# A change to a kernel

A Trainium2 kernel in raw Bass. Each change is traced through the code before it is run; then its result is given, and at the end why.

## The inputs

From the reference program:

~~~python
kernel_name = 'mk_xattn_ffn_d1_seqx_r8_1ece05'
~~~

The reference program's inputs, by name, type and shape:

~~~text
x: float32 [16, 256, 128]
ctx_768: float32 [16, 64, 96]
L0_xattn_Wq: float32 [128, 128]
L0_xattn_bq: float32 [128]
L0_xattn_Wk: float32 [96, 128]
L0_xattn_bk: float32 [128]
L0_xattn_Wv: float32 [96, 128]
L0_xattn_bv: float32 [128]
L0_xattn_Wo: float32 [128, 128]
L0_xattn_bo: float32 [128]
L0_ffn_gate_w: float32 [64, 128]
L0_ffn_gate_bias: float32 [64]
L0_ffn_eg_w: float32 [64, 64, 128]
L0_ffn_eu_w: float32 [64, 64, 128]
L0_ffn_ed_w: float32 [64, 128, 64]
L0_ffn_sg_w: float32 [128, 128]
L0_ffn_su_w: float32 [128, 128]
L0_ffn_sd_w: float32 [128, 128]
~~~

## The kernel

This version passes the check below. Parts that the changes do not touch are left out, as marked.

~~~python
from contextlib import ExitStack
import numpy as np
import concourse.bass as bass
from concourse import mybir
F32 = mybir.dt.float32
BF16 = mybir.dt.bfloat16
I32 = mybir.dt.int32
U32 = mybir.dt.uint32
ALU = mybir.AluOpType
ACT = mybir.ActivationFunctionType
AX = mybir.AxisListType
P = 128
B = 16
TPB = 2
TOK = TPB * P
KV = 64
D = 128
DC = 96
NH = 16
DH = D // NH
HP = NH // 2
VW = 32
RG = 4
HR = NH // RG
CHUNK = 2 * TOK
E = 64
INTER = 64
G = 8
TOPK = 6
QUAD = 4
SLOTS = 4
PAGES = E + B * TOK * TOPK // P
NQ = PAGES // QUAD
CODE, EXPERT, WEIGHT = D, D + 1, D + 2
PC = D + 3
FILL = B * TOK * TOPK // P // B
# ... lines 37 to 39 left out
NO_CODE = 1000000
SCALE = 1.0 / float(np.sqrt(DH))
# ... lines 42 to 51 stand in the diff
            return ctx.enter_context(nc.sbuf_tensor(name, shape, dt))
        def ps(name, cols):
            return ctx.enter_context(nc.psum_tensor(name, [P, cols], F32))
        def sem(name):
            return ctx.enter_context(nc.semaphore(name))
        bank_s = ps("bank_s", RG * CHUNK)
        bank_q = ps("bank_q", 512)
        bank_o = ps("bank_o", 512)
        bank_r = ps("bank_r", 512)
# ... lines 61 to 70 left out
        xb = sb("xb", [P, B * TPB, D])
        ident = sb("ident", [P, P])
        before = sb("before", [P, P])
        before_h = sb("before_h", [P, P], BF16)
        ones_h = sb("ones_h", [P, P], BF16)
        head_mask = sb("head_mask", [P, NH])
        mask_r = sb("mask_r", [P, HR])
        pick = sb("pick", [P, HR, KV])
        iota_e = sb("iota_e", [P, E])
        zeros = sb("zeros", [P, E])
# ... lines 81 to 84 left out
        bq_s = sb("bq_s", [D, 1])
        bqs_s = sb("bqs_s", [D, 1])
        bk_s = sb("bk_s", [D, 1])
        bv_s = sb("bv_s", [D, 1])
        bv_rep = sb("bv_rep", [D, P])
        bo_s = sb("bo_s", [P, D])
        bias_s = sb("bias_s", [P, D])
# ... lines 92 to 98 stand in the diff
        raw_w = sb("raw_w", [P, 6, P])
        st1 = sb("st1", [P, TPB, 6])
# ... lines 101 to 113 stand in the diff
        minus_max_t = sb("minus_max_t", [P, TOK])
        p_t = sb("p_t", [P, RG, CHUNK])
# ... lines 116 to 119 left out
        xn2 = [sb(f"xn2_{i}", [P, TPB, D]) for i in range(2)]
        x2_t = sb("x2_t", [P, TOK])
        sig = sb("sig", [P, TPB, E])
        score = sb("score", [P, TPB, E])
# ... lines 124 to 128 left out
        top = sb("top", [P, TPB, 8])
        top_at = sb("top_at", [P, TPB, 8], U32)
# ... lines 131 to 153 stand in the diff
        digits = sb("digits", [1, QUAD])
        expert_i = [sb(f"expert_i{j}", [1, 1], I32) for j in range(SLOTS)]
        y_s = [sb(f"y_s{j}", [P, QUAD, D]) for j in range(SLOTS)]
        pxt = [sb(f"pxt{j}", [P, QUAD * P]) for j in range(2)]
        s_act = sb("s_act", [P, QUAD, INTER])
        h_s = [sb(f"h_s{j}", [P, QUAD, INTER]) for j in range(2)]
# ... lines 160 to 166 left out
        x_first, x_rest, const_in, gate_in = sem("x_first"), sem("x_rest"), sem("const_in"), sem("gate_in")
        ctx_in, raw_in, prefilled = sem("ctx_in"), sem("raw_in"), sem("prefilled")
        values_zeroed = sem("values_zeroed")
        silu_loaded = sem("silu_loaded")
        zeroed, made, halved, empty_ready = sem("zeroed"), sem("made"), sem("halved"), sem("empty_ready")
# ... lines 172 to 191 stand in the diff
        pxt_done, pxt_ready, gu_done, act_ready, h_ready = sem("pxt_done"), sem("pxt_ready"), sem("gu_done"), sem("act_ready"), sem("h_ready")
        ht_done, ht_ready, y_done, y_ready = sem("ht_done"), sem("ht_ready"), sem("y_done"), sem("y_ready")
        sh_gate, sh_silu, sh_up, sh_ready, sh_done, sh_added = (sem("sh_gate"), sem("sh_silu"), sem("sh_up"), sem("sh_ready"),
                                                                sem("sh_done"), sem("sh_added"))
        ys_in = [sem(f"ys_in{j}") for j in range(SLOTS)]
        empty_zeroed, added, summed, out_done = sem("empty_zeroed"), sem("added"), sem("summed"), sem("out_done")
# ... lines 198 to 209 left out
        def stages(b):
            return 0 <= b + 2 < B, b + 1 < B, 0 <= b < B, 1 <= b <= B, 2 <= b <= B + 1, 3 <= b
        def phase1(body):
            for b in range(-1, 4):
                body(b, b % 2)
            return range(4, B - 4, 2), range(B - 4, B + 3)
        block = ctx.enter_context(nc.Block())
        @block.sync
        def _(sp):
# ... lines 219 to 248 left out
            sp.dma_start(raw_w[:, 4, :], sd).then_inc(raw_in, 16)
            sp.wait_ge(empty_ready, 1)
# ... lines 251 to 256 left out
            for b in range(4, B - 1):
                load_batch(b)
                prefill(b + 4)
            sp.wait_ge(wd_done, B)
# ... lines 261 to 268 stand in the diff
                    if not first:
                        sp.wait_ge(code_ready, q - SLOTS + 1)
                    sp.dma_start(pg[j][:, :, :], quad_v[bass.ds(q, 1), :, :, :].rearrange(
# ... lines 272 to 275 left out
            for j in range(SLOTS):
                sp.wait_ge(y_out[j], 16 * QUAD * NQ // SLOTS)
            sp.wait_ge(gu_done, NQ)
            def load_results(i, first):
                for j in range(SLOTS):
                    n = i * SLOTS + j
                    if not first:
                        sp.wait_ge(summed, n - SLOTS + 1)
                    sp.dma_start(ys[j], ys_v[:, bass.ds(n * 2, 2), :, :]).then_inc(ys_in[j], 16)
            load_results(0, True)
            for i in range(1, B // SLOTS):
                load_results(i, False)
            sp.wait_ge(out_done, 16 * B)
        @block.gpsimd
        def _(pool):
            pool.memset(ident[:, :], 0.0).then_inc(zeroed, 1)
# ... lines 292 to 298 stand in the diff
            pool.wait_ge(zeroed, 3)
            pool.affine_select(out=ident[:, :], in_=ident[:, :], compare_op=ALU.not_equal, fill=1.0, base=0,
                               pattern=[[-1, P]], channel_multiplier=1).then_inc(made, 1)
            pool.affine_select(out=before[:, :], in_=before[:, :], compare_op=ALU.is_ge, fill=0.0, base=-1,
                               pattern=[[1, P]], channel_multiplier=-1).then_inc(made, 1)
            pool.affine_select(out=head_mask[:, :], in_=head_mask[:, :], compare_op=ALU.is_ge, fill=0.0, base=0,
                               pattern=[[-DH, NH]], channel_multiplier=1).then_inc(halved, 1)
            pool.wait_ge(halved, 1)
            pool.affine_select(out=head_mask[:, :], in_=head_mask[:, :], compare_op=ALU.is_ge, fill=0.0, base=DH - 1,
# ... lines 308 to 380 stand in the diff
                    pool.wait_ge(code_ready, q + 1)
                    pool.wait_ge(y_ready, q + 1)
                    for g in range(QUAD):
                        pool.indirect_dma_start(out=results[:, :], out_offset=bass.IndirectOffsetOnAxis(
                            ap=codes[j][:, g:g + 1], axis=0), in_=y_s[j][:, g, :], in_offset=None,
                            bounds_check=B * TOK * TOPK - 1, oob_is_err=False).then_inc(y_out[j], 16)
# ... lines 387 to 389 left out
        def _(act):
            def copy(dst, src):
                return act.activation(dst, src, ACT.Copy)
            def transposed_x(n):
                act.wait_ge(xt_done, n + 1)
                copy(xn_t[:, :], bank_q[:, 0:TOK]).then_inc(xts_ready, 1)
# ... lines 396 to 403 stand in the diff
                copy(x_all[:, bass.ds(n * TOK, TOK)], bank_r[:, 0:TOK]).then_inc(x2t_ready, 1)
            def transposed_max(b):
                act.wait_ge(mxt_done, b + 1)
                copy(minus_max_t[:, :], bank_s[:, RG * CHUNK - TOK:]).then_inc(mxt_ready, 1)
            def exps(b):
                if b > 0:
                    act.wait_ge(pv_done, b)
                for c in range(RG):
                    act.wait_ge(chunk_done, RG * b + c + 1)
                    act.activation(p_t[:, c, :], chunk[c], ACT.Exp).then_inc(p_ready, 1)
# ... lines 414 to 423 stand in the diff
                for h in range(2):
                    rows = slice(h * KV, (h + 1) * KV)
# ... lines 426 to 443 stand in the diff
                     bank_w[:, :].rearrange("p (u e i) -> p u e i", u=2, e=4)).then_inc(wgu_ready, 1)
            def down_weights(w):
                act.wait_ge(wd_done, w + 2)
                for a in range(2):
                    copy(w_d[:, bass.ds(4 * w, 4), :].rearrange("p (j a) h -> p j a h", a=2)[:, :, a, :],
                         bank_w[a * INTER:(a + 1) * INTER, 0:2 * P].rearrange("p (j h) -> p j h", j=2)).then_inc(wd_ready, 1)
            def body(b, side):
# ... lines 451 to 469 stand in the diff
                    copy(o_t[:, :], bank_o[:, 0:TOK]).then_inc(ot_ready, 1)
# ... lines 471 to 487 stand in the diff
            copy(sg_t[:, :], bank_w[:, 0:P]).then_inc(wgu_ready, 1)
            copy(su_t[:, :], bank_w[:, P:2 * P]).then_inc(wgu_ready, 1)
            act.wait_ge(wd_done, 1)
            copy(sd_t[:, :], bank_w[:, 0:P]).then_inc(wd_ready, 2)
            loop, last = phase1(body)
# ... lines 493 to 500 left out
            def page_result(i, j, first):
# ... lines 502 to 505 left out
                for g in range(QUAD):
                    scaled = act.activation(y_s[j][:, g, :], bank_o[:, g * D:(g + 1) * D], ACT.Identity,
                                            scale=scales[j][:, g:g + 1])
# ... lines 509 to 540 left out
        def _(dve):
# ... lines 542 to 559 left out
            def aggregate(st, mv, mv_done):
                for t in range(TPB):
                    dve.bn_aggr(mv[:, t, :], st[:, t, :]).then_inc(mv_done, 1)
# ... lines 563 to 566 left out
            def routing(n, fillers):
                at = {}
                def chained(name, ins):
                    at[name] = len(at) + 1
                    ins.then_inc(route, 1)
                def after(name):
                    dve.wait_ge(route, n * ROUTE_STEPS + at[name])
# ... lines 574 to 589 stand in the diff
                after("groups")
                filler()
                for t in range(TPB):
                    chained(("top_groups", t), dve.max(grp_top[:, t, :], grp[:, t, :]))
                filler()
# ... lines 595 to 616 left out
                after(("chosen", 1))
                dve.tensor_scalar(chosen[:, :, :], msk_rep[:, :, 0:E], TAKEN, None, ALU.is_lt).then_inc(chosen_ready, 1)
                after("divisor")
                chained("factor", dve.reciprocal(wsum[:, :], wsum[:, :]))
                after("factor")
# ... lines 622 to 677 stand in the diff
                dve.reciprocal(rsum[:, :].rearrange("p (a v) -> p a v", v=2), pv[:, :, :, DH]).then_inc(rsum_done, 1)
            def divide_by_sum(b):
                dve.wait_ge(rsum_done, b + 1)
                dve.tensor_tensor(o_s[:, :, :].rearrange("p (a v) d -> p a v d", v=2), pv[:, :, :, 0:DH],
                                  rsum[:, :].rearrange("p (a v) -> p a v", v=2).unsqueeze(3).to_broadcast([P, TPB * HP, 2, DH]),
                                  ALU.mult).then_inc(o_ready, 1)
            def add_attention(b):
                dve.wait_ge(wo_done, b + 1)
                xt = xb[:, bass.ds(TPB * b, TPB), :]
                dve.tensor_tensor(xt, bank_o[:, TOK:2 * TOK].rearrange("p (t h) -> p t h", h=D), xt, ALU.add).then_inc(x2_done, 1)
            def residual_stats(n):
                for t in range(TPB):
                    stats(n, t, st2, st2_done)
            def first_stats(n, t):
# ... lines 692 to 697 stand in the diff
                    dve.wait_ge(scores_done, b + 1)
                    for j in range(TPB):
                        maxima(b, j)
                if s3:
# ... lines 702 to 730 stand in the diff
                    step()
            dve.wait_ge(x_first, 16)
            for t in range(TPB):
# ... lines 734 to 742 stand in the diff
            dve.wait_ge(values_zeroed, 2)
            for i in range(2):
                dve.memset(v_s[i][0:KV, :, DH:DH + 1], 1.0)
                dve.memset(v_s[i][KV:P, :, 2 * DH + 1:2 * DH + 2], 1.0)
            dve.wait_ge(x_rest, 16)
            dve.wait_ge(mv1_done, TPB)
            for t in range(TPB):
                stats(1, t, st1, st1_done)
            loop, last = phase1(body)
# ... lines 752 to 811 left out
        def _(pe):
            def transposes(outs, ins, done):
                for o, i in zip(outs, ins):
                    k = i.shape[0]
                    last = pe.transpose(o, i, ident[0:k, 0:k])
                last.then_inc(done, 1)
            def mm(dst, w, v):
                return pe.matmul(dst, w, v, start=True, stop=True)
# ... lines 820 to 826 left out
            def project(n):
# ... lines 828 to 830 left out
                mm(bank_q[:, TOK + KV:TOK + KV + D], ctx_t[:, :], wv_s[:, :]).then_inc(qkv_done, 1)
            def transpose_x2(n, side):
                pe.wait_ge(xn2_ready, TPB * (n + 1))
                pe.wait_ge(ranks_ready, n)
                transposes([bank_r[:, t * P:(t + 1) * P] for t in range(TPB)], [xn2[side][:, t, :] for t in range(TPB)], x2t_done)
            def logits(n):
                pe.wait_ge(x2t_ready, 2 * (n + 1))
                for t in range(TPB):
                    last = mm(bank_r[:, TOK + t * E:TOK + (t + 1) * E], x2_t[:, t * P:(t + 1) * P], gw_t[:, :])
# ... lines 840 to 848 stand in the diff
                transposes([bank_w[:, i * P:(i + 1) * P] for i in range(len(slots))], [raw_w[:, s, :] for s in slots], wgu_done)
            def down_weights(w):
                pe.wait_ge(wgu_ready, w + 2)
# ... lines 852 to 858 stand in the diff
                    for r in range(RG):
                        rows = slice(r * VW, (r + 1) * VW)
                        last = mm(chunk[r][:, j * TOK:(j + 1) * TOK], q_t[b % 2][rows, j * P:(j + 1) * P], k_exp[b % 2][rows, :])
                last.then_inc(scores_done, 1)
# ... lines 863 to 885 left out
            def values(b):
                pe.wait_ge(p_ready, RG * (b + 1))
                for a in range(HP):
                    j, half = a % RG, a // RG
                    last = mm(bank_o[j * VW:(j + 1) * VW, half * TOK:(half + 1) * TOK], v_s[b % 2][:, a, :],
                              p_t[:, a // 2, (a % 2) * TOK:(a % 2 + 1) * TOK])
                last.then_inc(pv_done, 1)
            def transpose_back(b):
                pe.wait_ge(raw_ready, b + 1)
                transposes([bank_o[:, i * P:(i + 1) * P] for i in range(2 * TPB)],
                           [o_raw[:, i % 2, (i // 2) * P:(i // 2 + 1) * P] for i in range(2 * TPB)], back_done)
            def body(b, side):
                s0, s1, s2, so, s3, s4 = stages(b)
                if s1:
                    transpose_x(b + 1)
                if so:
                    pe.wait_ge(vblk_ready, 2 * b)
# ... lines 903 to 918 stand in the diff
                if so:
                    pe.wait_ge(o_ready, b)
                    o_flat = o_s[:, :, :].rearrange("p h d -> p (h d)")
                    transposes([bank_o[:, t * P:(t + 1) * P] for t in range(TPB)],
                               [o_flat[:, t * P:(t + 1) * P] for t in range(TPB)], ot_done)
                if s1:
                    scores(b + 1)
                if so:
                    pe.wait_ge(ot_ready, b)
                    for t in range(TPB):
                        y = bank_o[:, TOK + t * D:TOK + (t + 1) * D]
                        pe.matmul(y, ident[:, :], bias_s[:, :], start=True, stop=False)
                        last = pe.matmul(y, o_t[:, t * P:(t + 1) * P], wo_s[:, :], start=False, stop=True)
                    last.then_inc(wo_done, 1)
                if s2:
                    gate_up_weights(b + 1, (0, 1, 2, 3))
                    down_weights(b + 1)
# ... lines 936 to 945 left out
            loop, last = phase1(body)
# ... lines 947 to 959 left out
            def gate_up(q, j, e):
                pe.wait_ge(pxt_ready, q + 1)
                for g in range(QUAD):
                    last = mm(gu_ps[j % 2][:, g * P:(g + 1) * P], pxt[j % 2][:, g * P:(g + 1) * P],
# ... lines 964 to 971 left out
            def down(q, j, e, first):
# ... lines 973 to 975 left out
                for g in range(QUAD):
                    last = mm(bank_o[:, g * D:(g + 1) * D], h_t[j % 2][:, g, :],
# ... lines 978 to 1033 left out
    args.append(nc.dram_tensor("pages", (PAGES * P, PC), F32, kind="Internal").ap())
# ... lines 1035 to 1037 left out
~~~

## The check

Each version is built for the chip and then run in the instruction-level simulator with its race detector on. The run must end, and the outputs must be finite and agree with the reference within bounds. A version can fail by a data race, a semaphore race, a deadlock, NaN or inf, wrong values, a read of memory that it has not written, or a refusal by the build. The simulator fills memory that was never written with NaN and refuses most reads of bytes that still belong to an earlier tile.

## Change 1, to the kernel above

~~~diff
--- before.py
+++ after.py
@@ -42,10 +42,10 @@
 EPS = 1e-5
 BIG = 3.0e38
 TAKEN = -1.0e38
-ROUTE_STEPS = 20
-PLACE_STEPS = 21
+ROUTE_STEPS = 18
+PLACE_STEPS = 30
 NCONST = 9
-MADE = 12
+MADE = 13
 def build(nc, x, ctx_rows, wq, bq, wk, bk, wv, bv, wo, bo, gate_w, gate_bias, eg, eu, ed, sg, su, sd, out, pages, results):
     with ExitStack() as ctx:
         def sb(name, shape, dt=F32):
@@ -92,7 +92,8 @@
         gw_t = sb("gw_t", [D, E])
         gw_raw = sb("gw_raw", [E, D])
         gb_s = sb("gb_s", [P, E])
-        eps_s = sb("eps_s", [P, 2 * TPB])
+        gb_half = sb("gb_half", [P, E])
+        bkm_s = sb("bkm_s", [P, HR])
         minus_half = sb("minus_half", [P, 2 * TPB])
         empty = sb("empty", [P, FILL, PC])
         ctx_s = sb("ctx_s", [P, DC])
@@ -101,13 +102,13 @@
         mv = sb("mv", [P, 2 * TPB, 2])
         mv1, mv2 = mv[:, 0:TPB, :], mv[:, TPB:, :]
         ve = sb("ve", [P, 2 * TPB])
+        nmr = [sb(f"nmr{i}", [P, 2 * TPB]) for i in range(2)]
         rstd = [sb(f"rstd{i}", [P, 2 * TPB]) for i in range(2)]
         st2 = sb("st2", [P, TPB, 6])
         xn = sb("xn", [P, TPB, D])
         xn_t = sb("xn_t", [P, TOK])
         ctx_t = sb("ctx_t", [DC, P])
         q_t = [sb(f"q_t{i}", [P, TOK]) for i in range(2)]
-        k_t = sb("k_t", [P, KV])
         k_exp = [sb(f"k_exp{i}", [P, HR * KV]) for i in range(2)]
         v_s = [sb(f"v_s{i}", [P, HP, VW]) for i in range(2)]
         minus_max = sb("minus_max", [P, TPB, P])
@@ -131,23 +132,27 @@
         wsum = sb("wsum", [P, TPB])
         weight = sb("weight", [P, TPB, TOPK])
         chosen = sb("chosen", [P, TPB, E], BF16)
-        ranks = sb("ranks", [P, 2, TPB, E])
+        ranks = sb("ranks", [P, TPB + 1, E])
         fill = sb("fill", [P, E])
         base2 = sb("base2", [P, E])
         next_page = [sb(f"next_page{t}", [P, E]) for t in range(TPB)]
-        rank = sb("rank", [P, E])
+        rank = sb("rank", [P, TPB, E])
         filled_to = sb("filled_to", [P, E])
+        full = sb("full", [P, E])
         opens = sb("opens", [P, E])
+        first = sb("first", [P, E])
         jump = sb("jump", [P, E])
-        jumped = sb("jumped", [P, E])
-        row = sb("row", [P, E])
+        jumped = sb("jumped", [P, TPB, E])
+        row = sb("row", [P, TPB, E])
         move = sb("move", [P, E])
         picked = sb("picked", [P, TOPK, E])
-        expert_f = [sb(f"expert_f{t}", [P, TOPK]) for t in range(TPB)]
-        place = [sb(f"place{t}", [P, TOPK]) for t in range(TPB)]
-        place_i = [sb(f"place_i{t}", [P, TOPK], I32) for t in range(TPB)]
-        payload = [sb(f"payload{t}", [P, TOPK, PC]) for t in range(TPB)]
-        pg = [sb(f"pg{j}", [P, QUAD, PC]) for j in range(SLOTS)]
+        expert_f = sb("expert_f", [P, TPB, TOPK])
+        place = sb("place", [P, TPB, TOPK])
+        place_i = [[sb(f"place_i{i}_{t}", [P, TOPK], I32) for t in range(TPB)] for i in range(2)]
+        pg_all = sb("pg", [P, SLOTS * QUAD, PC])
+        pg = [pg_all[:, j * QUAD:(j + 1) * QUAD, :] for j in range(SLOTS)]
+        payload = [buf.rearrange("p (t k) c -> p t k c", t=TPB)
+                   for buf in (sb("payload", [P, TPB * TOPK, PC])[:, :, :], pg_all[:, 0:TPB * TOPK, :])]
         codes = [sb(f"codes{j}", [P, QUAD], I32) for j in range(SLOTS)]
         scales = [sb(f"scales{j}", [P, QUAD]) for j in range(SLOTS)]
         digit = sb("digit", [1, QUAD])
@@ -172,20 +177,20 @@
         dve_made, bvrep_ready, bias_done, bias_ready = sem("dve_made"), sem("bvrep_ready"), sem("bias_done"), sem("bias_ready")
         gwt_done, gwt_ready = sem("gwt_done"), sem("gwt_ready")
         st1_done, mv1_done, st2_done, mv2_done = sem("st1_done"), sem("mv1_done"), sem("st2_done"), sem("mv2_done")
-        ve_done, rstd_done = sem("ve_done"), sem("rstd_done")
-        xc_ready, xn_ready, xt_done, xts_ready = sem("xc_ready"), sem("xn_ready"), sem("xt_done"), sem("xts_ready")
-        qkv_done, k_ready, q_ready = sem("qkv_done"), sem("k_ready"), sem("q_ready")
+        ve_done, rstd_done, nmr_done = sem("ve_done"), sem("rstd_done"), sem("nmr_done")
+        xn_ready, xt_done, xts_ready = sem("xn_ready"), sem("xt_done"), sem("xts_ready")
+        qkv_done, q_ready = sem("qkv_done"), sem("q_ready")
         kexp_ready, vblk_ready = sem("kexp_ready"), sem("vblk_ready")
         scores_done, mx_done, mxt_done, mxt_ready = sem("scores_done"), sem("mx_done"), sem("mxt_done"), sem("mxt_ready")
         chunk_done, p_ready, pv_done = sem("chunk_done"), sem("p_ready"), sem("pv_done")
         raw_ready, back_done = sem("raw_ready"), sem("back_done")
         rsum_done, o_ready, ot_done, ot_ready = sem("rsum_done"), sem("o_ready"), sem("ot_done"), sem("ot_ready")
         wo_done, x2_done = sem("wo_done"), sem("x2_done")
-        x2c_ready, xn2_ready, x2t_done, x2t_ready = sem("x2c_ready"), sem("xn2_ready"), sem("x2t_done"), sem("x2t_ready")
+        xn2_ready, x2t_done, x2t_ready = sem("xn2_ready"), sem("x2t_done"), sem("x2t_ready")
         logit_done, sig_ready, route, chosen_ready = sem("logit_done"), sem("sig_ready"), sem("route"), sem("chosen_ready")
         ranks_done, ranks_ready, placed = sem("ranks_done"), sem("ranks_ready"), sem("placed")
         payload_x, place_ready, code_ready, digits_done, packed = sem("payload_x"), sem("place_ready"), sem("code_ready"), sem("digits_done"), sem("packed")
-        scattered = [sem(f"scattered{t}") for t in range(TPB)]
+        scattered = [[sem(f"scattered{i}_{t}") for t in range(TPB)] for i in range(2)]
         wgu_done, wgu_ready, wd_done, wd_ready = sem("wgu_done"), sem("wgu_ready"), sem("wd_done"), sem("wd_ready")
         page_in = [sem(f"page_in{j}") for j in range(SLOTS)]
         y_out = [sem(f"y_out{j}") for j in range(SLOTS)]
@@ -261,8 +266,9 @@
             load_raw(B - 1)
             prefill(FILLS - 2)
             prefill(FILLS - 1)
-            for t in range(TPB):
-                sp.wait_ge(scattered[t], 16 * TOPK * B)
+            for i in range(2):
+                for t in range(TPB):
+                    sp.wait_ge(scattered[i][t], 16 * TOPK * B // 2)
             def load_quads(i, first):
                 for j in range(SLOTS):
                     q = i * SLOTS + j
@@ -292,7 +298,6 @@
             pool.memset(before[:, :], 1.0).then_inc(zeroed, 1)
             pool.memset(head_mask[:, :], 1.0).then_inc(zeroed, 1)
             pool.memset(zeros[:, :], 0.0).then_inc(made, 1)
-            pool.memset(eps_s[:, :], EPS).then_inc(made, 1)
             pool.memset(minus_half[:, :], -0.5).then_inc(made, 1)
             pool.memset(grp[:, :, G:], BIG).then_inc(made, 1)
             pool.memset(msk[:, :, E:], BIG).then_inc(made, 1)
@@ -308,73 +313,45 @@
                                pattern=[[DH, NH]], channel_multiplier=-1).then_inc(made, 1)
             pool.iota(iota_e[:, :], [[1, E]], base=0, channel_multiplier=0,
                       allow_small_or_imprecise_dtypes=True).then_inc(made, 1)
-            pool.iota(base2[:, :], [[P, E]], base=2 * P, channel_multiplier=0,
+            pool.iota(base2[:, :], [[P, E]], base=P, channel_multiplier=0,
                       allow_small_or_imprecise_dtypes=True).then_inc(made, 1)
-            for t in range(TPB):
-                pool.iota(payload[t][:, :, CODE].bitcast(I32), [[1, TOPK]], base=t * P * TOPK - TOK * TOPK,
-                          channel_multiplier=TOPK).then_inc(made, 1)
+            for i in range(2):
+                for t in range(TPB):
+                    pool.iota(payload[i][:, t, :, CODE].bitcast(I32), [[1, TOPK]], base=(t * P + (i - 2) * TOK) * TOPK,
+                              channel_multiplier=TOPK).then_inc(made, 1)
             for i in range(2):
                 pool.memset(v_s[i][:, :, :], 0.0).then_inc(values_zeroed, 1)
-            def inverse_deviations(b, side, first, after):
-                part = slice(first, after)
-                pool.tensor_tensor(ve[:, part], mv[:, part, 1], eps_s[:, part], ALU.add).then_inc(ve_done, 1)
+            def inverse_deviations(b):
+                s0, s1, s2, so, s3, s4 = stages(b)
+                part = slice(0 if s0 else TPB, 2 * TPB if s3 else TPB)
                 pool.wait_ge(ve_done, b + 3)
-                pool.tensor_tensor(rstd[side][:, part], ve[:, part], minus_half[:, part], ALU.pow).then_inc(rstd_done, 1)
-            def centre(n, dst, part, centred):
-                pool.tensor_tensor(dst[:, :, :], xb[:, bass.ds(TPB * n, TPB), :], mv[:, part, 0:1].to_broadcast([P, TPB, D]),
-                                   ALU.subtract).then_inc(centred, 1)
-            of_x, of_x2 = slice(0, TPB), slice(TPB, 2 * TPB)
-            def expand_k(n):
-                pool.wait_ge(k_ready, n + 1)
-                pool.tensor_tensor(k_exp[n % 2][:, :].rearrange("p (h k) -> p h k", k=KV),
-                                   k_t[:, :].unsqueeze(1).to_broadcast([P, HR, KV]),
-                                   mask_r[:, :].unsqueeze(2).to_broadcast([P, HR, KV]),
-                                   ALU.mult).then_inc(kexp_ready, 1)
+                if s0 and b > -1:
+                    pool.wait_ge(xn_ready, TPB * (b + 1))
+                if b > 3:
+                    pool.wait_ge(xn2_ready, TPB * min(b - 3, B))
+                pool.tensor_tensor(rstd[b % 2][:, part], ve[:, part], minus_half[:, part], ALU.pow).then_inc(rstd_done, 1)
             def wait_payload(n, t):
                 pool.wait_ge(place_ready, TPB * n + t + 1)
                 pool.wait_ge(payload_x, TPB * n + t + 1)
                 pool.wait_ge(prefilled, 16 * (n + FILLS_AHEAD))
-            def scatter(t, ks=range(TOPK)):
-                for k in ks:
+            def scatter(n, t):
+                wait_payload(n, t)
+                for k in range(TOPK):
                     pool.indirect_dma_start(out=pages[:, :], out_offset=bass.IndirectOffsetOnAxis(
-                        ap=place_i[t][:, k:k + 1], axis=0), in_=payload[t][:, k, :],
-                        in_offset=None).then_inc(scattered[t], 16)
-            def body(b, side):
+                        ap=place_i[n % 2][t][:, k:k + 1], axis=0), in_=payload[n % 2][:, t, k, :],
+                        in_offset=None).then_inc(scattered[n % 2][t], 16)
+            def body(b):
                 s0, s1, s2, so, s3, s4 = stages(b)
-                if s3:
-                    pool.wait_ge(mv2_done, TPB * (b - 1))
-                    if not isinstance(b, int) or b >= 4:
-                        pool.wait_ge(payload_x, TPB * (b - 3))
-                    centre(b - 2, xn2[side], of_x2, x2c_ready)
-                if s0:
-                    pool.wait_ge(mv1_done, TPB * (b + 3))
-                    pool.wait_ge(xt_done, b + 2)
+                if b >= 4:
+                    scatter(b - 4, 0)
+                if b == 4:
+                    scatter(b - 4, 1)
                 if s0 or s3:
-                    inverse_deviations(b, side, 0 if s0 else TPB, 2 * TPB if s3 else TPB)
-                if s3:
-                    pool.wait_ge(rstd_done, b + 3)
-                    pool.wait_ge(x2c_ready, b - 1)
-                    pool.tensor_tensor(xn2[side][:, :, :], xn2[side][:, :, :],
-                                       rstd[side][:, of_x2].unsqueeze(2).to_broadcast([P, TPB, D]), ALU.mult).then_inc(xn2_ready, TPB)
-                if s0:
-                    centre(b + 2, xn, of_x, xc_ready)
-                if s1:
-                    expand_k(b + 1)
-                if s4:
-                    wait_payload(b - 3, 0)
-                    scatter(0)
-                    wait_payload(b - 3, 1)
-                    scatter(1)
-            pool.wait_ge(dve_made, 1)
-            pool.wait_ge(mv1_done, TPB)
-            inverse_deviations(-2, 0, 0, TPB)
-            centre(0, xn, of_x, xc_ready)
-            loop, last = phase1(body)
-            for b in range(loop.start, loop.stop, loop.step):
-                body(b, 0)
-                body(b + 1, 1)
-            for b in last:
-                body(b, b % 2)
+                    inverse_deviations(b)
+                if b > 4:
+                    scatter(b - 4, 1)
+            for b in range(-2, B + 4):
+                body(b)
             def quads(i):
                 for j in range(SLOTS):
                     q = i * SLOTS + j
@@ -396,8 +373,10 @@
                 copy(ctx_t[:, :], bank_q[0:DC, TOK:TOK + P]).then_inc(xts_ready, 1)
             def evacuate_qk(n):
                 act.wait_ge(qkv_done, n + 1)
-                act.activation(k_t[:, :], bank_q[:, TOK:TOK + KV], ACT.Identity, bias=bk_s[:, 0:1]).then_inc(k_ready, 1)
                 act.activation(q_t[n % 2][:, :], bank_q[:, 0:TOK], ACT.Identity, bias=bqs_s[:, 0:1], scale=SCALE).then_inc(q_ready, 1)
+                for i in range(HR):
+                    act.activation(k_exp[n % 2][:, i * KV:(i + 1) * KV], bank_q[:, TOK:TOK + KV], ACT.Identity,
+                                   bias=bkm_s[:, i:i + 1], scale=mask_r[:, i:i + 1]).then_inc(kexp_ready, 1)
             def transposed_x2(n):
                 act.wait_ge(x2t_done, n + 1)
                 copy(x2_t[:, :], bank_r[:, 0:TOK]).then_inc(x2t_ready, 1)
@@ -414,10 +393,10 @@
             def copy_raw(b):
                 act.wait_ge(pv_done, b + 1)
                 copy(o_raw[:, :, :].rearrange("p s q -> p (s q)"), bank_o[:, :]).then_inc(raw_ready, 1)
-            def sigmoid_exp(n):
+            def half_tanh(n):
                 act.wait_ge(logit_done, n + 1)
-                act.activation(sig[:, :, :].rearrange("p t e -> p (t e)"), bank_r[:, TOK:TOK + TPB * E], ACT.Exp,
-                               scale=-1.0).then_inc(sig_ready, 1)
+                act.activation(sig[:, :, :].rearrange("p t e -> p (t e)"), bank_r[:, TOK:TOK + TPB * E], ACT.Tanh,
+                               scale=0.5).then_inc(sig_ready, 1)
             def evacuate_v(n):
                 if n > 1:
                     act.wait_ge(pv_done, n - 1)
@@ -426,18 +405,26 @@
                     copy(v_s[n % 2][rows, :, h * (DH + 1):h * (DH + 1) + DH],
                          bank_q[rows, TOK + KV:TOK + KV + D].rearrange("p (a h d) -> p a h d", h=2, d=DH)[
                              :, :, h, :]).then_inc(vblk_ready, 1)
-            def scale_x(n, side):
-                act.wait_ge(xc_ready, n + 1)
-                for t in range(TPB):
-                    act.activation(xn[:, t, :], xn[:, t, :], ACT.Identity, scale=rstd[side][:, t:t + 1]).then_inc(xn_ready, 1)
+            def normalise(n, tile, dst, side, at, done):
+                act.wait_ge(nmr_done, at + 3)
+                for t in range(TPB):
+                    c = tile + t
+                    act.activation(dst[:, t, :], xb[:, TPB * n + t, :], ACT.Identity, bias=nmr[side][:, c:c + 1],
+                                   scale=rstd[side][:, c:c + 1]).then_inc(done, 1)
+            def normalise_x(n, side):
+                normalise(n, 0, xn, side, n - 2, xn_ready)
+            def normalise_x2(n, side):
+                if n >= 2:
+                    act.wait_ge(payload_x, TPB * (n - 1))
+                normalise(n, TPB, xn2[side], side, n + 2, xn2_ready)
             def copy_ranks(n):
                 act.wait_ge(ranks_done, n + 1)
-                act.wait_ge(placed, PLACE_STEPS * TPB * n)
-                copy(ranks[:, :, :, :].rearrange("p a t e -> p (a t e)"), bank_r[:, 0:TOK]).then_inc(ranks_ready, 1)
+                act.wait_ge(placed, PLACE_STEPS * n)
+                copy(ranks[:, :, :].rearrange("p a e -> p (a e)"), bank_r[:, 0:(TPB + 1) * E]).then_inc(ranks_ready, 1)
             def fill_payload(n, side, t):
                 act.wait_ge(xn2_ready, TPB * n + t + 1)
-                act.wait_ge(scattered[t], 16 * TOPK * n)
-                copy(payload[t][:, :, 0:D], xn2[side][:, t, :].unsqueeze(1).to_broadcast([P, TOPK, D])).then_inc(payload_x, 1)
+                act.wait_ge(scattered[n % 2][t], 16 * TOPK * (n // 2))
+                copy(payload[n % 2][:, t, :, 0:D], xn2[side][:, t, :].unsqueeze(1).to_broadcast([P, TOPK, D])).then_inc(payload_x, 1)
             def gate_up_weights(w):
                 act.wait_ge(wgu_done, w + 2)
                 copy(w_gu[:, bass.ds(4 * w, 4), :].rearrange("p e (u i) -> p u e i", u=2),
@@ -451,19 +438,21 @@
                 s0, s1, s2, so, s3, s4 = stages(b)
                 if s1:
                     transposed_x(b + 1)
+                if s4:
+                    copy_ranks(b - 3)
                 if so:
                     copy_raw(b - 1)
                 if s2:
                     transposed_max(b)
-                if s4:
-                    copy_ranks(b - 3)
                 if s1:
                     evacuate_qk(b + 1)
                 if s2:
                     exps(b)
                 if s4:
                     fill_payload(b - 3, 1 - side, 0)
+                    fill_payload(b - 3, 1 - side, 1)
                 if s3:
+                    normalise_x2(b - 2, side)
                     transposed_x2(b - 2)
                 if so:
                     act.wait_ge(ot_done, b)
@@ -471,17 +460,15 @@
                 if s1:
                     evacuate_v(b + 1)
                 if s3:
-                    sigmoid_exp(b - 2)
-                if s4:
-                    fill_payload(b - 3, 1 - side, 1)
+                    half_tanh(b - 2)
                 if s0:
-                    scale_x(b + 2, side)
+                    normalise_x(b + 2, side)
                 if s2:
                     gate_up_weights(b)
                     down_weights(b)
             act.wait_ge(gwt_done, 1)
             copy(gw_t[:, :], bank_r[:, 0:E]).then_inc(gwt_ready, 1)
-            scale_x(0, 0)
+            normalise_x(0, 0)
             act.wait_ge(dve_made, 2)
             act.wait_ge(const_in, 16 * NCONST)
             act.wait_ge(wgu_done, 1)
@@ -574,16 +561,10 @@
                 def filler():
                     if fillers:
                         fillers.pop(0)()
-                flat = lambda t: t[:, :, :].rearrange("p t e -> p (t e)")
                 dve.wait_ge(sig_ready, n + 1)
-                chained("one_more", dve.tensor_scalar(flat(sig), flat(sig), 1.0, None, ALU.add))
-                filler()
-                after("one_more")
-                chained("sigmoid", dve.reciprocal(flat(score), flat(sig)))
-                filler()
-                after("sigmoid")
-                chained("score", dve.tensor_tensor(score[:, :, :], score[:, :, :],
-                                                   gb_s[:, :].unsqueeze(1).to_broadcast([P, TPB, E]), ALU.add))
+                chained("score", dve.scalar_tensor_tensor(out=score[:, :, :], in0=sig[:, :, :], scalar=0.5,
+                                                          in1=gb_half[:, :].unsqueeze(1).to_broadcast([P, TPB, E]),
+                                                          op0=ALU.mult, op1=ALU.add))
                 after("score")
                 chained("groups", dve.tensor_reduce(grp[:, :, 0:G], score[:, :, :].rearrange("p t (g e) -> p t g e", g=G),
                                                     AX.X, ALU.max))
@@ -622,56 +603,68 @@
                 chained("weight", dve.tensor_tensor(weight[:, :, :], top[:, :, 8 - TOPK:8],
                                                     wsum[:, :].unsqueeze(2).to_broadcast([P, TPB, TOPK]), ALU.mult))
                 assert len(at) == ROUTE_STEPS
-            def find_places(n, t):
-                at = {}
-                base = PLACE_STEPS * (TPB * n + t)
-                def chained(name, ins):
-                    at[name] = len(at) + 1
-                    ins.then_inc(placed, 1)
-                def after(name):
-                    dve.wait_ge(placed, base + at[name])
+            places_at = {}
+            def place_step(n, name, ins):
+                places_at.setdefault(name, len(places_at) + 1)
+                ins.then_inc(placed, 1)
+            def after_place_step(n, name):
+                dve.wait_ge(placed, PLACE_STEPS * n + places_at[name])
+            def find_rows(n):
+                chained = lambda name, ins: place_step(n, name, ins)
+                after = lambda name: after_place_step(n, name)
+                pay = payload[n % 2]
+                both = lambda t: t[:, :].unsqueeze(1).to_broadcast([P, TPB, E])
                 dve.wait_ge(ranks_ready, n + 1)
-                if not (isinstance(n, int) and n == 0 and t == 0):
-                    dve.wait_ge(placed, base - TOPK)
-                chained("filled_to", dve.tensor_tensor(filled_to[:, :], ranks[:, 1, t, :], fill[:, :], ALU.add))
-                chained("rank", dve.tensor_tensor(rank[:, :], ranks[:, 0, t, :], fill[:, :], ALU.add))
-                dve.wait_ge(scattered[t], 16 * TOPK * n)
-                chained("expert", dve.tensor_copy(payload[t][:, :, EXPERT].bitcast(U32), top_at[:, t, 8 - TOPK:8]))
-                chained("expert_f", dve.tensor_copy(expert_f[t][:, :], top_at[:, t, 8 - TOPK:8]))
+                if n > 0:
+                    dve.wait_ge(placed, PLACE_STEPS * n)
+                chained("filled_to", dve.tensor_tensor(filled_to[:, :], ranks[:, TPB, :], fill[:, :], ALU.add))
+                chained("rank", dve.tensor_tensor(rank[:, :, :], ranks[:, 0:TPB, :], both(fill), ALU.add))
+                for t in range(TPB):
+                    dve.wait_ge(scattered[n % 2][t], 16 * TOPK * (n // 2))
+                chained("expert", dve.tensor_copy(pay[:, :, :, EXPERT].bitcast(U32), top_at[:, :, 8 - TOPK:8]))
                 after("filled_to")
-                chained("opens", dve.tensor_scalar(opens[:, :], filled_to[:, :], float(P), None, ALU.is_gt))
-                chained("weight", dve.tensor_copy(payload[t][:, :, WEIGHT], weight[:, t, :]))
-                code = payload[t][:, :, CODE].bitcast(I32)
-                chained("code", dve.tensor_scalar(code, code, TOK * TOPK, None, ALU.add))
+                chained("full", dve.tensor_scalar(full[:, :], filled_to[:, :], float(P), None, ALU.is_gt))
+                chained("expert_f", dve.tensor_copy(expert_f[:, :, :], top_at[:, :, 8 - TOPK:8]))
                 after("rank")
-                chained("row_here", dve.scalar_tensor_tensor(out=row[:, :], in0=rank[:, :], scalar=-2.0 * P, in1=base2[:, :],
-                                                             op0=ALU.add, op1=ALU.add))
+                chained("row_here", dve.scalar_tensor_tensor(out=row[:, :, :], in0=rank[:, :, :], scalar=-float(P),
+                                                             in1=both(base2), op0=ALU.add, op1=ALU.add))
+                after("full")
+                chained("opens", dve.scalar_tensor_tensor(out=opens[:, :], in0=filled_to[:, :], scalar=2.0 * P, in1=full[:, :],
+                                                          op0=ALU.is_gt, op1=ALU.add))
+                chained("weight", dve.tensor_copy(pay[:, :, :, WEIGHT], weight[:, :, :]))
                 after("opens")
-                chained("pages", dve.tensor_tensor_scan(next_page[t][:, :], opens[:, :], zeros[:, :],
-                                                        next_page[1 - t][:, E - 1:E], ALU.add, ALU.add))
+                chained("pages", dve.tensor_tensor_scan(next_page[n % 2][:, :], opens[:, :], zeros[:, :],
+                                                        next_page[1 - n % 2][:, E - 1:E], ALU.add, ALU.add))
                 chained("fill", dve.scalar_tensor_tensor(out=fill[:, :], in0=opens[:, :], scalar=-float(P),
                                                          in1=filled_to[:, :], op0=ALU.mult, op1=ALU.add))
                 after("pages")
-                chained("jump", dve.scalar_tensor_tensor(out=jump[:, :], in0=next_page[t][:, :], scalar=float(P),
+                chained("first", dve.tensor_tensor(first[:, :], next_page[n % 2][:, :], opens[:, :], ALU.subtract))
+                code = pay[:, :, :, CODE].bitcast(I32)
+                chained("code", dve.tensor_scalar(code, code, 2 * TOK * TOPK, None, ALU.add))
+                after("first")
+                chained("jump", dve.scalar_tensor_tensor(out=jump[:, :], in0=first[:, :], scalar=float(P),
                                                          in1=base2[:, :], op0=ALU.mult, op1=ALU.subtract))
+                chained("on", dve.scalar_tensor_tensor(out=base2[:, :], in0=opens[:, :], scalar=float(P), in1=base2[:, :],
+                                                       op0=ALU.mult, op1=ALU.add))
                 after("jump")
-                chained("jumped", dve.scalar_tensor_tensor(out=jumped[:, :], in0=rank[:, :], scalar=float(P), in1=jump[:, :],
-                                                           op0=ALU.is_ge, op1=ALU.mult))
-                chained("move", dve.scalar_tensor_tensor(out=move[:, :], in0=jump[:, :], scalar=float(P), in1=opens[:, :],
-                                                         op0=ALU.add, op1=ALU.mult))
+                chained("jumped", dve.scalar_tensor_tensor(out=jumped[:, :, :], in0=rank[:, :, :], scalar=float(P),
+                                                           in1=both(jump), op0=ALU.is_ge, op1=ALU.mult))
+                chained("move", dve.tensor_tensor(move[:, :], jump[:, :], full[:, :], ALU.mult))
                 after("jumped")
-                chained("row", dve.tensor_tensor(row[:, :], row[:, :], jumped[:, :], ALU.add))
+                chained("row", dve.tensor_tensor(row[:, :, :], row[:, :, :], jumped[:, :, :], ALU.add))
                 after("move")
                 chained("base2", dve.tensor_tensor(base2[:, :], base2[:, :], move[:, :], ALU.add))
-                after("row")
+            def pick_rows(n, t):
+                if t == 0:
+                    after_place_step(n, "row")
                 for k in range(TOPK):
-                    chained(("pick", k), dve.scalar_tensor_tensor(
-                        out=picked[:, k, :], in0=iota_e[:, :], scalar=expert_f[t][:, k:k + 1], in1=row[:, :],
-                        op0=ALU.is_equal, op1=ALU.mult, accum_out=place[t][:, k:k + 1]))
-                assert len(at) == PLACE_STEPS
+                    place_step(n, ("pick", t, k), dve.scalar_tensor_tensor(
+                        out=picked[:, k, :], in0=iota_e[:, :], scalar=expert_f[:, t, k:k + 1], in1=row[:, t, :],
+                        op0=ALU.is_equal, op1=ALU.mult, accum_out=place[:, t, k:k + 1]))
+                assert t == 0 or len(places_at) == PLACE_STEPS
             def places_to_int(n, t):
-                dve.wait_ge(placed, PLACE_STEPS * (TPB * n + t + 1))
-                dve.tensor_copy(place_i[t][:, :], place[t][:, :]).then_inc(place_ready, 1)
+                after_place_step(n, ("pick", t, TOPK - 1))
+                dve.tensor_copy(place_i[n % 2][t][:, :], place[:, t, :]).then_inc(place_ready, 1)
             pv = bank_o[:, :].rearrange("p (a e) -> p a e", e=VW)[:, :, 0:2 * (DH + 1)].rearrange("p a (v e) -> p a v e", e=DH + 1)
             def sum_inverse(b):
                 dve.wait_ge(back_done, b + 1)
@@ -692,6 +685,22 @@
                 if t == 0:
                     dve.wait_ge(mv1_done, TPB * n)
                 stats(n, t, st1, st1_done)
+            def deviations(b):
+                s0, s1, s2, so, s3, s4 = stages(b)
+                part = slice(0 if s0 else TPB, 2 * TPB if s3 else TPB)
+                if s0:
+                    dve.wait_ge(mv1_done, TPB * (b + 3))
+                if s3:
+                    dve.wait_ge(mv2_done, TPB * (b - 1))
+                if b > -2:
+                    dve.wait_ge(rstd_done, b + 2)
+                dve.tensor_scalar(ve[:, part], mv[:, part, 1], EPS, None, ALU.add).then_inc(ve_done, 1)
+            def shifts(b):
+                s0, s1, s2, so, s3, s4 = stages(b)
+                part = slice(0 if s0 else TPB, 2 * TPB if s3 else TPB)
+                dve.wait_ge(rstd_done, b + 3)
+                dve.scalar_tensor_tensor(out=nmr[b % 2][:, part], in0=mv[:, part, 0], scalar=-1.0, in1=rstd[b % 2][:, part],
+                                         op0=ALU.mult, op1=ALU.mult).then_inc(nmr_done, 1)
             def body(b, side):
                 s0, s1, s2, so, s3, s4 = stages(b)
                 if s2:
@@ -702,29 +711,36 @@
                     dve.wait_ge(x2_done, b - 1)
                     residual_stats(b - 2)
                     dve.wait_ge(st2_done, TPB * (b - 1))
-                    dve.wait_ge(rstd_done, b + 2)
+                if s0 or s3:
+                    dve.wait_ge(nmr_done, b + 2)
                 if s0:
                     dve.wait_ge(st1_done, TPB * (b + 3))
-                    dve.wait_ge(xc_ready, b + 2)
                 if s3:
                     aggregate(st2, mv2, mv2_done)
                 if s0:
                     aggregate(st1, mv1, mv1_done)
+                if s0 or s3:
+                    deviations(b)
                 if s4:
-                    find_places(b - 3, 0)
+                    find_rows(b - 3)
                 if so:
                     sum_inverse(b - 1)
                 if s4:
-                    places_to_int(b - 3, 0)
+                    pick_rows(b - 3, 0)
                 if so:
                     divide_by_sum(b - 1)
                 if s4:
-                    find_places(b - 3, 1)
+                    places_to_int(b - 3, 0)
+                if s0 or s3:
+                    shifts(b)
+                if s4:
+                    pick_rows(b - 3, 1)
                 nothing = lambda: None
-                fillers = [(lambda: places_to_int(b - 3, 1)) if s4 else nothing, nothing,
-                           (lambda: add_attention(b - 1)) if so else nothing, nothing]
-                if not isinstance(b, int) or b + 3 < B:
+                fillers = [nothing, (lambda: places_to_int(b - 3, 1)) if s4 else nothing]
+                if b + 3 < B:
                     fillers += [lambda: first_stats(b + 3, 0), nothing, lambda: first_stats(b + 3, 1)]
+                if so:
+                    fillers += [lambda: add_attention(b - 1)]
                 if s3:
                     routing(b - 2, fillers)
                 for step in fillers:
@@ -734,9 +750,13 @@
                 stats(0, t, st1, st1_done)
             dve.wait_ge(st1_done, TPB)
             aggregate(st1, mv1, mv1_done)
+            deviations(-2)
             dve.tensor_copy(before_h[:, :], before[:, :])
+            shifts(-2)
             dve.wait_ge(const_in, 16 * NCONST)
-            dve.tensor_scalar(bqs_s[:, :], bq_s[:, :], SCALE, None, ALU.mult).then_inc(dve_made, 1)
+            dve.tensor_scalar(bqs_s[:, :], bq_s[:, :], SCALE, None, ALU.mult)
+            dve.tensor_scalar(gb_half[:, :], gb_s[:, :], 0.5, None, ALU.add)
+            dve.tensor_scalar(bkm_s[:, :], mask_r[:, :], bk_s[:, 0:1], None, ALU.mult).then_inc(dve_made, 1)
             dve.tensor_scalar(bv_rep[:, :], wo_s[:, :], 0.0, bv_s[:, 0:1], ALU.mult, ALU.add).then_inc(bvrep_ready, 1)
             dve.wait_ge(bias_done, 1)
             dve.tensor_tensor(bias_s[:, :], bank_o[:, 0:D], bo_s[:, :], ALU.add).then_inc(bias_ready, 1)
@@ -840,9 +860,11 @@
                 last.then_inc(logit_done, 1)
             def count_choosers(n):
                 pe.wait_ge(chosen_ready, n + 1)
-                m = chosen[:, :, :].rearrange("p t e -> p (t e)")
-                mm(bank_r[:, 0:TPB * E], before_h[:, :], m)
-                mm(bank_r[:, TPB * E:2 * TPB * E], ones_h[:, :], m).then_inc(ranks_done, 1)
+                mm(bank_r[:, 0:E], before_h[:, :], chosen[:, 0, :])
+                pe.matmul(bank_r[:, E:2 * E], before_h[:, :], chosen[:, 1, :], start=True, stop=False)
+                pe.matmul(bank_r[:, E:2 * E], ones_h[:, :], chosen[:, 0, :], start=False, stop=True)
+                pe.matmul(bank_r[:, 2 * E:3 * E], ones_h[:, :], chosen[:, 0, :], start=True, stop=False)
+                pe.matmul(bank_r[:, 2 * E:3 * E], ones_h[:, :], chosen[:, 1, :], start=False, stop=True).then_inc(ranks_done, 1)
             def gate_up_weights(w, slots):
                 pe.wait_ge(raw_in, 48 * (w + 1))
                 pe.wait_ge(wd_ready, 2 * w)
@@ -852,7 +874,7 @@
                 transposes([bank_w[:, i * P:(i + 1) * P] for i in range(2)], [raw_w[:, 4 + i, :] for i in range(2)], wd_done)
             def scores(b):
                 pe.wait_ge(q_ready, b + 1)
-                pe.wait_ge(kexp_ready, b + 1)
+                pe.wait_ge(kexp_ready, HR * (b + 1))
                 if b > 0:
                     pe.wait_ge(p_ready, RG * b)
                 for j in range(TPB):
@@ -903,16 +925,16 @@
                     if b > 1:
                         pe.wait_ge(x2_done, b - 1)
                     values(b - 1)
+                if s4:
+                    count_choosers(b - 3)
+                if so:
+                    transpose_back(b - 1)
                 if s2:
                     transpose_max(b)
-                if s4:
-                    count_choosers(b - 3)
                 if s1:
                     project(b + 1)
                 if s2:
                     shifted_scores(b)
-                if so:
-                    transpose_back(b - 1)
                 if s3:
                     transpose_x2(b - 2, side)
                     logits(b - 2)
~~~

### Trace

1. The diff, hunk by hunk.
- Constants: ROUTE_STEPS 18, PLACE_STEPS 30, MADE 13.
- Buffers: `eps_s` and `k_t` go. New are `gb_half`, `bkm_s`, `nmr[2]`, `full`, `first`. `rank`, `row`, `jumped` hold both tiles and `ranks` is [P,3,E]. `payload[1]` is a view of `pg_all` rows 0..11.
- Semaphores: `nmr_done` is new; `xc_ready`, `k_ready`, `x2c_ready` go; `scattered[i][t]`.
- SP: four waits before the page phase.
- Pool: only pow and scatters remain, with scatter(b-4).
- ACT: builds `k_exp`, normalises x and x2, uses Tanh, copies 192 rank columns earlier.
- DVE: shorter routing, `find_rows`, `pick_rows`, `deviations`, `shifts`, new filler order, setup constants.
- PE: `count_choosers` makes three groups in `bank_r`; it and `transpose_back` move earlier; the kexp wait is HR*(b+1).

2. Counts. Routing loses "one_more" and "sigmoid": 20-2=18. `find_rows` chains filled_to, rank, expert, full, expert_f, row_here, opens, weight, pages, fill, first, code, jump, on, jumped, move, row, base2 = 18, plus 12 picks = 30. MADE loses eps and gains two iotas: 12-1+2=13. All agree.

3. Statistics handshake. `shifts(-2)` makes nmr_done 1, and body -1 waits b+2=1. Stages s0 or s3 hold for every b from -1 to 17, so the count stays b+3 after `shifts(b)`. `deviations(b)` waits `rstd_done, b + 2`, so pool has finished with `ve`. Pool waits `ve_done, b + 3`. At b=17 all three reach 20; b=18 does none.

4. Can pool overwrite `rstd[b%2]` while ACT reads it? At b=0 it waits xn_ready 2, which is `normalise_x(0)`. At b=4 it waits xn2_ready 2, which is `normalise_x2(0)` from body 2. At b=13 it waits xn_ready 28. At b=17 only the x2 half is written, and it waits xn2_ready 28. `nmr[b%2]` is written after rstd_done b+3, so it inherits those waits. The next `aggregate` follows `nmr_done, b + 2`, covering the reads of `mv`. Closed.

5. `minus_half` on pool: the old `pool.wait_ge(dve_made, 1)` is gone. Pool's first pow now waits `ve_done` from DVE. DVE reads `before` for `before_h` with no wait printed beside it, so its wait on the pool setup lies in the left-out opening lines. Each Q7 core also reads only its own partitions of `minus_half`, and the Trainium skill's GPSIMD page limits the stale-read hazard to partitions of a different core.

6. `xn` rewrite: pool used to wait `xt_done`. ACT in body b first runs `transposed_x(b + 1)`, which waits xt_done b+2, then writes `xn` for b+2. For `xn2[side]`, `normalise_x2` waits `payload_x, TPB * (n - 1)`, and the PE read of n-2 was waited for in `transposed_x2(n-2)`. `nmr_done, at + 3` is n+5 for x2, which body n+2 supplies.

7. `k_exp`: ACT computes mask*k + mask*bk, equal to (k+bk)*mask. `bkm_s` is read after `dve_made, 2`. Its increment sits on the last of three DVE writes, after `bqs_s` and `gb_half`; the Trainium skill's PSUM page calls the VectorE queue strict FIFO. `mask_r`'s writer is left out; if it is DVE, the st1_done and rstd_done waits stand in between. PE's next write of `bank_q` is behind `scores`, which waits all four reads. `k_exp[n%2]` was last read by body n-2's PE work, which precedes `project(n)`.

8. `bank_r` counting. Group 0:64 is one matmul. Group 64:128 starts, then accumulates with start=False; group 128:192 likewise. Does a later start=True clear the bits of an open group? The Trainium skill's PSUM page says it clears the whole bank's bits but not data. Each group is finished before the next starts, so sums survive. Tile 1 gets before·c1 + ones·c0, and the total is ones·(c0+c1). Earlier ACT reads of `bank_r` precede sig_ready, hence chosen_ready; `transpose_x2` waits `ranks_ready, n`.

9. Row arithmetic. `base2` now means base+P: row_here = rank-P+base2 = rank+base. filled_to is at most 128+256=384, so opens is 0, 1 or 2. first = next_page-opens. A rank of at least 128 gives rank-128+first*128, correct also for 256 and above, as the second page follows the first. The new base2 when full is old+opens*P+(first*P-old) = (first+opens)*P, which is the last opened page plus P. fill = filled_to-P*opens. The scan alternates n%2: n=0 reads `next_page[1]`, as before.

10. Same-engine hazards in `find_rows`. row_here waits rank, full waits filled_to, opens waits full, pages and fill wait opens, first waits pages, jump waits first, jumped and move wait jump, row waits jumped, base2 waits move (16, so on=14 is done). One pair lacks a wait: "jump" reads `base2` and "on" writes it next. This is write-after-read in one FIFO queue. The VectorE page says the next op does not start until the pipe empties, and its stale-data warning concerns read-after-write. "on" consumes nothing that "jump" produces. No physical fault, with some residual doubt about the detector.

11. Picks: t=0 waits "row". For t=1, `picked` is rewritten after `places_to_int(n, 0)` waited on pick (0,5). The next batch waits `placed, PLACE_STEPS * n`. `top_at` and `weight` are read before `routing(b-2)` rewrites them.

12. Payload reuse. Batch n waits scattered[n%2][t] for 96*(n//2): n=2 needs 96, given by scatter(0); n=15 needs 672, given by batches 1,3..13. Every increment issued so far is included, so partial DMA counts cannot satisfy it. SP waits 16*6*16//2=768 on each before loading `pg`, so the alias is free. Codes: n=0 gives -3072+3072=0; n=1 gives -1536+3072=1536, correct. `place_i[n%2]` is rewritten after the same waits. Pool runs b up to 19, so batch 15 is scattered.

13. Deadlock in body b. PE: values(b-1), count(b-3), transpose_back, transpose_max, project, shifted scores, transpose_x2. ACT: copy_ranks needs count; copy_raw needs values; exps need shifted scores; then normalise_x2 needs shifts(b). DVE shifts needs ranks_ready, back_done and rstd_done. Pool's pow needs scatter(b-4,0), whose inputs come from body b-1 of DVE and ACT. `scatter(b-5,1)` likewise needs only body b-2 work. The late filler `add_attention(b-1)` waits wo_done b, which needs ot_ready, o_ready and exps, all supplied before it. DVE's scattered wait for batch b-3 needs scatter(b-5), from pool body b-1. No cycle.

14. Scores: 0.5*tanh(x/2)+0.5+bias equals the sigmoid plus bias. ACT's overwrite of `sig` follows logits(n), which follows the chosen_ready wait of n-1. Operand shapes [P,2,64] and [P,2,6] agree. SBUF growth is about 1.3 KiB; the total cannot be formed.

15. Weighing: no count, address or cycle fails. The riskiest new access is the `payload[1]` view over `pg_all`, closed by SP's `sp.wait_ge(scattered[i][t], 16 * TOPK * B // 2)`. The unfenced "jump"/"on" pair is the remaining doubt, together with the left-out setup lines. The forecast is that the version passes.

Verdict before the run: it passes the check (chance of passing: 77 in 100).

### Result

The version passed the check. It also gave the right result on a Trainium2 chip.

## Why change 1 passed

A near version failed with a semaphore race:

~~~text
SemaphoreRace: DVE (I-4106) waits for semaphore $163 scattered0 >= 96, which can be met by Pool (I-428) (incremented it to 16), Pool (I-431) (incremented it to 32), Pool (I-434) (incremented it to 48), Pool (I-437) (incremented it to 64), Pool (I-440) (incremented it to 80), Pool (I-443) (incremented it to 96) and also by Pool (I-474) (incremented it to 112), Pool (I-477) (incremented it to 128), Pool (I-480) (incremented it to 144), Pool (I-483) (incremented it to 160), Pool (I-486) (incremented it to 176), Pool (I-489) (incremented it to 192): on hardware the wait may pass after either.
~~~

From that version to this one (the hunks that bear on the fault; one other is left out):

~~~diff
--- before.py
+++ after.py
@@ -191,5 +191,5 @@
         ranks_done, ranks_ready, placed = sem("ranks_done"), sem("ranks_ready"), sem("placed")
         payload_x, place_ready, code_ready, digits_done, packed = sem("payload_x"), sem("place_ready"), sem("code_ready"), sem("digits_done"), sem("packed")
-        scattered = [sem(f"scattered{t}") for t in range(TPB)]
+        scattered = [[sem(f"scattered{i}_{t}") for t in range(TPB)] for i in range(2)]
         wgu_done, wgu_ready, wd_done, wd_ready = sem("wgu_done"), sem("wgu_ready"), sem("wd_done"), sem("wd_ready")
         page_in = [sem(f"page_in{j}") for j in range(SLOTS)]
@@ -339,5 +340,5 @@
                     pool.indirect_dma_start(out=pages[:, :], out_offset=bass.IndirectOffsetOnAxis(
                         ap=place_i[n % 2][t][:, k:k + 1], axis=0), in_=payload[n % 2][:, t, k, :],
-                        in_offset=None).then_inc(scattered[t], 16)
+                        in_offset=None).then_inc(scattered[n % 2][t], 16)
             def body(b):
                 s0, s1, s2, so, s3, s4 = stages(b)
@@ -423,6 +424,5 @@
             def fill_payload(n, side, t):
                 act.wait_ge(xn2_ready, TPB * n + t + 1)
-                if n >= 2:
-                    act.wait_ge(scattered[t], 16 * TOPK * (n - 1))
+                act.wait_ge(scattered[n % 2][t], 16 * TOPK * (n // 2))
                 copy(payload[n % 2][:, t, :, 0:D], xn2[side][:, t, :].unsqueeze(1).to_broadcast([P, TOPK, D])).then_inc(payload_x, 1)
             def gate_up_weights(w):
@@ -620,7 +620,6 @@
                 chained("filled_to", dve.tensor_tensor(filled_to[:, :], ranks[:, TPB, :], fill[:, :], ALU.add))
                 chained("rank", dve.tensor_tensor(rank[:, :, :], ranks[:, 0:TPB, :], both(fill), ALU.add))
-                if n >= 2:
-                    for t in range(TPB):
-                        dve.wait_ge(scattered[t], 16 * TOPK * (n - 1))
+                for t in range(TPB):
+                    dve.wait_ge(scattered[n % 2][t], 16 * TOPK * (n // 2))
                 chained("expert", dve.tensor_copy(pay[:, :, :, EXPERT].bitcast(U32), top_at[:, :, 8 - TOPK:8]))
                 after("filled_to")
~~~

The place most easily broken is reuse of a payload buffer. Payloads are now double-buffered, so batch n needs the scatters of batch n-2 finished while those of n-1 may be in flight.

The lines that keep it right are `.then_inc(scattered[n % 2][t], 16)` and `dve.wait_ge(scattered[n % 2][t], 16 * TOPK * (n // 2))`, with the same wait in `fill_payload`. For n=2 the wait is 96 on the even semaphore, which only batch 0 has raised. Batch 1 raises the odd one. Batch 2 cannot raise it before its own payload and places are ready, so each wait asks for every increment issued so far.

The near version kept one semaphore per t and waited `16 * TOPK * (n - 1)`, 96 for n=2. Its message lists six Pool increments up to 96 and six more up to 192, likely batches 0 and 1. The DVE wait is likely the one in `find_rows`.

The message gives the rule for the wait: different increments can meet it. The Trainium skill's DMA page gives the chip's reason: two DMAs in flight on one semaphore can fill the count before the first has landed. The kernel before the change waited `16 * TOPK * n` on a single buffer, again every increment issued.

The trace in hindsight. The forecast was right. Step 12 decided it: "Every increment issued so far is included, so partial DMA counts cannot satisfy it" is a sufficient condition, which the near version did not meet. Step 15 ranked the `pg_all` view higher, but step 12 had closed both.

Step 14 is false: "SBUF growth is about 1.3 KiB". The printed shapes add 1104 bytes per partition before any padding, about 1.1 KiB.

Step 10 is false as a full rule: "the next op does not start until the pipe empties". The Trainium skill's VectorE page adds that a next op that is not held starts earlier. The pass settles the detector's view of "jump" and "on".

Step 5 rested on left-out lines for the wait before `before_h`, and step 7 on the unseen writer of `mask_r`.

To carry over. When a DMA source buffer is doubled so that one batch's scatters may be in flight while an earlier batch's are awaited, check that each wait asks for every increment its semaphore can have received by then, except those ordered after the increments that it counts. A separate semaphore per buffer gives that.
